# A change to a kernel

A Trainium2 kernel in raw Bass. Each change is traced through the code before it is run; then its result is given, and at the end why.

## The inputs

From the reference program:

~~~python
kernel_name = 'mk_recurrent_d2_jaxref_r8_9f4800'
~~~

The reference program's inputs, by name, type and shape:

~~~text
L0_attn_in_features: float32 [4, 1024, 128]
L0_attn_W_q: float32 [128, 128]
L0_attn_W_k: float32 [128, 128]
L0_attn_W_v: float32 [128, 128]
L0_attn_W_o: float32 [128, 128]
L0_ffn_W1: float32 [512, 128]
L0_ffn_b1: float32 [512]
L0_ffn_W2: float32 [128, 512]
L0_ffn_b2: float32 [128]
L0_ffn_scale: float32 []
L1_attn_Wq: float32 [128, 128]
L1_attn_Wk: float32 [128, 128]
L1_attn_Wv: float32 [128, 128]
L1_attn_Wg: float32 [128, 128]
L1_ffn_router_w: float32 [8, 128]
L1_ffn_router_b: float32 [8]
L1_ffn_fc1_w: float32 [8, 512, 128]
L1_ffn_fc1_b: float32 [8, 512]
L1_ffn_fc2_w: float32 [8, 128, 512]
L1_ffn_fc2_b: float32 [8, 128]
L1_ffn_layer_scale: float32 [8, 128]
~~~

## The kernel

This version passes the check below. Parts that the changes do not touch are left out, as marked.

~~~python
from contextlib import ExitStack
import numpy as np
import concourse.bass as bass
from concourse import mybir
F32 = mybir.dt.float32
BF16 = mybir.dt.bfloat16
I32 = mybir.dt.int32
ALU = mybir.AluOpType
ACT = mybir.ActivationFunctionType
AX = mybir.AxisListType
P = 128
B, S, D = 4, 1024, 128
H, DH = 16, 8
NT = S // P
NTILES = B * NT
HALF = 512
FF = 512
FC = FF // P
QUADS = H // 4
ROWS = 64
# ... lines 21 to 28 left out
SLOT_TILES = -(-CAP // P)
# ... lines 30 to 32 left out
ROW = D + 1
FRONT = [(t, c) for t in range(1, NT) for c in range((t + 3) // 4)]
MASKED = -1.0e30
# ... lines 36 to 43 left out
class Space:
# ... lines 45 to 51 left out
    def sb(self, name, shape, dt=F32):
        return self.stack.enter_context(self.nc.sbuf_tensor(name, shape, dt))
    def psum(self, name):
        return self.stack.enter_context(self.nc.psum_tensor(name, [P, 8, HALF], F32))
# ... lines 56 to 59 left out
def turn(it, i):
    return lambda per, n: (i * per + n if it is None else it * (2 * per) + i * per + n)
def in_register(engine, value):
    return value if isinstance(value, int) else engine.snap(value)
def split_rows(dst, it, rows):
    return [one(dst, it)[:, :, DH * r:DH * r + DH, :].rearrange("a h d s -> (a h) d s") for r in rows]
def project_and_ffn(nc, A):
    with Space(nc) as m:
# ... lines 68 to 75 left out
        scale = m.sb("scaleA", [P, 1])
# ... lines 77 to 84 left out
        terms = m.sb("termsA", [P, 2, 4, HALF])
# ... lines 86 to 92 left out
        hT = m.sb("hTA", [P, FC, HALF])
# ... lines 94 to 109 left out
        with nc.Block() as block:
            @block.sync
            def _(sp):
# ... lines 113 to 115 left out
                for dst, src in consts:
                    sp.dma_start(dst[:], src).then_inc(loaded, 16)
                sp.dma_start(b2[:, :], A["b2"].broadcast_to((P, D))).then_inc(loaded, 16)
                sp.dma_start(scale[:, :], A["scale"].broadcast_to((P, 1))).then_inc(loaded, 16)
                sp.wait_ge(ready, 5)
                for i, n in enumerate(("q0", "k0")):
# ... lines 122 to 125 left out
                def pair(it, last):
# ... lines 127 to 134 left out
                    def store_parts(i, name, part):
                        for j, rows in ((0, q_rows[i]), (1, k_rows[i])):
                            for dst in rows[name]:
                                sp.dma_start(dst, part[:, i, j, :]).then_inc(stored[i], 16)
                    for i in range(2):
# ... lines 140 to 150 left out
                        for half, n in enumerate(("u", "u_all")):
# ... lines 152 to 161 left out
            def _(dve):
# ... lines 163 to 184 left out
                def pair(it, last):
                    for i in range(2):
                        at, ahead = turn(it, i), turn(it, i + 1)
                        def rope(half):
                            c = slice(half * HALF, half * HALF + HALF)
# ... lines 190 to 196 left out
                        nc.vector.tensor_scalar(odd[:, :], xnT[:, i, 2:18:2], scale[:, 0:1], None,
# ... lines 198 to 226 left out
            def _(pool):
# ... lines 228 to 236 left out
                def pair(it, last):
                    for i in range(2):
# ... lines 239 to 241 left out
                        halves = [slice(half * HALF, half * HALF + HALF) for half in range(2)]
                        for half, c in enumerate(halves):
# ... lines 244 to 248 left out
                        for half, c in enumerate(halves):
# ... lines 250 to 253 left out
                        for half, c in enumerate(halves):
# ... lines 255 to 262 left out
            def _(act):
                def columns(at, i, half):
                    act.wait_ge(turned, at(2, half + 1))
                    nc.scalar.copy(xnT[:, i, half * HALF:half * HALF + HALF], ps[:, half, :]).then_inc(xnT_ready, 1)
# ... lines 267 to 270 left out
                def pair(it, last):
                    for i in range(2):
                        at, ahead = turn(it, i), turn(it, i + 1)
                        def first_part(half):
                            c = slice(half * HALF, half * HALF + HALF)
                            act.wait_ge(roped_ready, at(2, half + 3))
                            nc.scalar.copy(hi[:, i, :, c], roped[:, :, c]).then_inc(hi_ready, 1)
                        def second_part(half):
                            c = slice(half * HALF, half * HALF + HALF)
# ... lines 280 to 289 left out
                        for half in range(2):
                            act.wait_ge(v_done, at(2, half + 1))
                            nc.scalar.copy(
                                vaug[:, i, 4 * half:4 * half + 4, :, 0:DH].rearrange("p t h d -> p (t h) d"),
                                ps[:, 6 + half, :].rearrange("p (g d) -> p g d", d=DH)).then_inc(v_kept, 1)
# ... lines 295 to 306 left out
            def _(pe):
# ... lines 308 to 315 left out
                def pair(it, last):
                    for i in range(2):
                        at, ahead = turn(it, i), turn(it, i + 1)
                        def project(half):
                            for j in range(4):
                                ins = nc.tensor.matmul(ps[:, 2 + j, :], w_proj[:, j, :],
                                                       xnT[:, i, half * HALF:half * HALF + HALF], start=True, stop=True)
                            ins.then_inc(projected, 1)
                        def feed_forward(half):
                            for c in range(FC):
                                nc.tensor.matmul(ps[:, 2 + c, :], w1e[:, c * P:c * P + P],
                                                 xnT[:, i, half * HALF:half * HALF + HALF], start=True,
                                                 stop=True).then_inc(h_done, 1)
                            for t in range(4):
                                for c in range(FC):
                                    if t == 0:
                                        pe.wait_ge(gelu_done, at(2 * FC, half * FC + c + 1))
                                    ins = nc.tensor.matmul(ps[:, 6 + half, t * P:t * P + P], hT[:, c, t * P:t * P + P],
                                                           w2e[:, c, :], start=(c == 0), stop=(c == FC - 1))
                            ins.then_inc(u_done, 1)
                        pe.wait_ge(xnT_ready, at(2, 1))
                        project(0)
                        pe.wait_ge(xnT_ready, at(2, 2))
                        for j in range(8):
                            ins = nc.tensor.matmul(ps[:, j // 4, (j % 4) * P:(j % 4) * P + P], pick[:, j, :], xn[:, 0, :],
                                                   start=True, stop=True)
                        ins.then_inc(outer_done, 1)
                        pe.wait_ge(u_ready, at(2, 1))
                        for t in range(NT):
                            ins = nc.tensor.matmul(ps[:, 6 + t // 4, (t % 4) * P:(t % 4) * P + P],
                                                   xnT[:, i, t * P:t * P + P], w_proj[:, 4, :], start=True, stop=True)
                            if t % 4 == 3:
                                ins.then_inc(v_done, 1)
                        pe.wait_ge(terms_ready, at(2, 1))
                        project(1)
                        pe.wait_ge(terms_ready, at(2, 2))
                        pe.wait_ge(w_ready, at(1, 1))
                        pe.wait_ge(v_kept, at(2, 2))
                        feed_forward(0)
                        if not last or i == 0:
                            transposes(ahead)
                        feed_forward(1)
                with pe.Fori(0, B // 2 - 1) as it:
                    pair(it, False)
                pair(B // 2 - 1, True)
def attention(nc, A):
# ... lines 362 to 385 stand in the diff
        st = [ps[:, RING + i, :] for i in range(BANKS)]
        pv = ps[:, 7, :]
        ident = m.sb("identB", [P, P])
        choose, hide, hide_later = (m.sb(n, [P, 2, P], BF16) for n in ("chooseB", "hideB", "hide_laterB"))
# ... lines 390 to 396 stand in the diff
        loaded, emptied, slots_cleared = m.sem("constB"), m.sem("emptiedB"), m.sem("slots_clearedB")
        in_loaded = [m.sem(f"in_loadedB{s}") for s in range(QUADS)]
        st_done, exp_done, pv_done = (m.sem(n) for n in ("st_doneB", "exp_doneB", "pv_doneB"))
        out_kept, out_stored = m.sem("out_keptB"), [m.sem(f"out_storedB{c}") for c in range(2)]
        max_done, max_read, combined, neg_hi = (m.sem(n) for n in ("max_doneB", "max_readB", "combinedB", "neg_hiB"))
        neg_placed = [m.sem(f"neg_placedB{p}") for p in range(2)]
        LOADS, PLACED, STORED = 16 * 5, 16 * 2, 16 * 4
        half = [slice(ROWS * i, ROWS * i + ROWS0) for i in range(2)]
        full_half = [slice(ROWS * i, ROWS * i + ROWS) for i in range(2)]
        with nc.Block() as block:
            @block.sync
            def _(sp):
                def load(x):
                    b, s = divmod(x, QUADS)
                    for i in range(2):
                        heads = slice(4 * s + i, 4 * s + 4, 2)
                        for dst, src in ((q, A["q0"]), (k, A["k0"])):
                            sp.dma_start(dst[half[i], s, :, :], src[b, heads].rearrange("h r s -> r h s")).then_inc(in_loaded[s], 16)
                    sp.dma_start(v[:, s, :, :], A["v0"][b].rearrange("p (t f) -> p t f", t=NT)[
                        :, :, s * 4 * VW:(s + 1) * 4 * VW]).then_inc(in_loaded[s], 16)
                def place(x):
                    for part in range(2):
                        sp.dma_start(q[AUG + part:AUG + part + ROWS + 1:ROWS, x % QUADS, :, :],
                                     neg[:, x % 2, part, :]).then_inc(neg_placed[x % 2], 16)
                def store(x, c):
                    b, s = divmod(x, QUADS)
                    sp.wait_ge(out_kept, 2 * x + c + 1)
                    for hq in range(4):
                        sp.dma_start(A["o0"][b, 4 * s + hq, :, c * HALF:(c + 1) * HALF],
                                     out[VW * hq:VW * hq + 2 * DH, c, :]).then_inc(out_stored[c], 16)
                load(0)
                for dst, src in ((ident, "ident"), (choose, "choose"), (hide, "hide"), (hide_later, "hide_later")):
                    sp.dma_start(dst[:], A[src]).then_inc(loaded, 16)
                for x in range(1, QUADS):
                    load(x)
                sp.wait_ge(max_read, place_of[0, None] + 1)
                place(0)
                sp.wait_ge(emptied, 2)
                for e in range(NE):
                    sp.dma_start(A["slot_x"][e * SLOTS:(e + 1) * SLOTS, :].rearrange("(t p) c -> p t c", p=P),
                                 empty[:, :, :]).then_inc(slots_cleared, 16)
                for g in range(2 * NTILES // 4):
                    sp.dma_start(A["back"][g * 4 * P:(g + 1) * 4 * P, :].rearrange("(t p) c -> p t c", p=P),
                                 empty[:, 0:4, 0:D]).then_inc(slots_cleared, 16)
                for x in range(NQ):
                    store(x, 0)
                    if x + 1 < NQ:
                        sp.wait_ge(max_read, place_of[x + 1, None] + 1)
                        place(x + 1)
                    store(x, 1)
                    if x + QUADS < NQ:
                        sp.wait_ge(pv_done, SLOTS_B * (x + 1))
                        load(x + QUADS)
                for c in range(2):
                    sp.wait_ge(out_stored[c], STORED * NQ)
                sp.wait_ge(slots_cleared, 16 * (NE + 2 * NTILES // 4))
            @block.vector
            def _(dve):
                for n, (x, g) in enumerate(order):
                    if n == AHEAD:
                        nc.vector.memset(empty[:, :, 0:D], 0.0).then_inc(emptied, 1)
                        nc.vector.memset(empty[:, :, D], float(2 * N)).then_inc(emptied, 1)
                    par = x % 2
                    dve.wait_ge(max_done, n + 1)
                    if g is None:
                        turned = mxb[n % RING][0:32, 0:P]
                        if x >= 2:
                            dve.wait_ge(neg_placed[par], PLACED * (x // 2))
                        nc.vector.tensor_scalar(neg[:, par, 0, :], turned, -1.0, None, ALU.mult).then_inc(neg_hi, 1)
                        dve.wait_ge(neg_hi, x + 1)
# ... lines 467 to 476 stand in the diff
            @block.scalar
            def _(act):
                def keep(x, c):
                    act.wait_ge(pv_done, SLOTS_B * x + (4 if c == 0 else SLOTS_B))
                    if x:
# ... lines 482 to 500 stand in the diff
            def _(pe):
                def turn_over(x):
                    n = place_of[x, None]
                    pe.wait_ge(max_read, n - RING + 1)
                    pe.wait_ge(combined, x + 1)
                    nc.tensor.transpose(mxb[n % RING][0:32, 0:P], mx[:, x % 2, :, :, :].rearrange("p a b t -> p (a b t)"),
                                        ident[:, :]).then_inc(max_done, 1)
# ... lines 508 to 590 stand in the diff
                    products(*y)
def between_layers(nc, A):
    with Space(nc) as m:
        ps = m.psum("psC")
        ident = m.sb("identC", [P, P])
        tables = m.sb("tablesC", [P, 4, S])
        w_out = m.sb("w_outC", [P, D])
        w_proj = m.sb("w_projC", [P, 4, P])
        w_vg = m.sb("w_vgC", [P, 2, P])
        w_router, b_router = m.sb("w_routerC", [P, NE]), m.sb("b_routerC", [P, NE])
        same_head = m.sb("same_headC", [P, P])
        eps, power = m.sb("epsC", [P, NT]), m.sb("powC", [P, NT])
        den, rden = m.sb("denC", [P, B, P]), m.sb("rdenC", [P, B, P])
        oT, scale = m.sb("oTC", [P, S]), m.sb("scaleC", [P, S])
        x, u, gate = m.sb("xC", [P, NT, D]), m.sb("uC", [P, NT, D]), m.sb("gateC", [P, NT, D])
        headT = m.sb("headTC", [P, S])
        x1 = m.sb("x1C", [P, NT, D])
        stat, mom = m.sb("statC", [P, NT, 6]), m.sb("momC", [P, NT, 2])
        held = m.sb("heldC", [P, 1])
        var, rstd = m.sb("varC", [P, NT]), m.sb("rstdC", [P, NT])
        xn, xnT = m.sb("xnC", [P, NT, D]), m.sb("xnTC", [P, 2, S])
        terms = m.sb("termsC", [P, 2, 4, HALF])
        roped, rest = m.sb("ropedC", [P, 2, S]), m.sb("restC", [P, 2, S])
        hi, mid, lo = (m.sb(n, [P, 2, 2, S], BF16) for n in ("hiC", "midC", "loC"))
        v, gate1 = m.sb("vC", [P, 2, NT, D]), m.sb("gate1C", [P, 2, NT, D])
        logits = m.sb("logitsC", [P, 2, NT, NE])
        k_tok = m.sb("k_tokC", [P, NT, P])
        chunk_state = m.sb("chunk_stateC", [P, NT, P])
        state = m.sb("stateC", [P, NT, P])
        inter = m.sb("interC", [P, 2, S])
        names = ("first_const const init den_loaded rden_ready rden_stored in_loaded gated head_ready s_done x1_half x1_ready stats "
                 "moments var_ready rstd_ready xn_ready turned xnT_ready projected vg_done v_kept g_kept router_done "
                 "logits_ready terms_ready roped_ready hi_ready rest_ready mid_ready lo_ready k_turned k_kept chunk_done "
                 "chunk_ready state_ready inter_done inter_kept x1_stored").split()
        g = {n: m.sem(n + "C") for n in names}
        stored = [m.sem(f"storedC{i}") for i in range(2)]
        first_consts = [(ident, "ident"), (w_out, "w_outT")]
        consts = [(w_proj, "w_proj1"), (w_router, "w_routerT"), (w_vg, "w_vg1"), (tables, "tables1"), (same_head, "same_head")]
        STORES = 12 + 4
        LOADS = 16 * 4
        halves = [slice(half * HALF, half * HALF + HALF) for half in range(2)]
        fours = [slice(4 * half, 4 * half + 4) for half in range(2)]
        with nc.Block() as block:
            @block.sync
            def _(sp):
                by_token = lambda ap: ap.rearrange("a (t p) c -> p (a t) c", p=P)
                def sources(batch):
                    at = bass.ds(batch, 1)
                    return ((oT[:, :], A["o0"][at][:, :, 0:DH, :].rearrange("a h r s -> (a h) r s")),
                            (scale[:, :], A["rden"][at].rearrange("a h s -> (a h) s")[:, None, :].broadcast_to((H, DH, S))),
                            (x[:, :, :], by_token(A["x"][at])), (u[:, :, :], by_token(A["u"][1:B + 1][at])))
                def load(batch_sources):
                    for dst, src in batch_sources:
                        sp.dma_start(dst, src).then_inc(g["in_loaded"], 16)
                for b in range(B):
                    sp.dma_start(den[:, b, :], A["o0"][b, :, DH, :].rearrange("h (c i) -> h c i", i=P)).then_inc(g["den_loaded"], 16)
# ... lines 647 to 650 left out
                for dst, src in first_consts:
                    sp.dma_start(dst[:], A[src]).then_inc(g["first_const"], 16)
# ... lines 653 to 658 left out
                for dst, src in consts:
                    sp.dma_start(dst[:], A[src]).then_inc(g["const"], 16)
# ... lines 661 to 667 left out
                def pair(it, last):
# ... lines 669 to 682 left out
                    def store_parts(i, name, part):
                        for j, rows in ((0, q_rows[i]), (1, k_rows[i])):
                            for dst in rows[name]:
                                sp.dma_start(dst, part[:, i, j, :]).then_inc(stored[i], 16)
# ... lines 687 to 715 left out
            def _(dve):
# ... lines 717 to 726 left out
                def heads(at):
                    dve.wait_ge(g["in_loaded"], at(LOADS, LOADS))
                    for half, c in enumerate(halves):
                        nc.vector.tensor_tensor(headT[:, c], oT[:, c], scale[:, c], ALU.mult).then_inc(g["head_ready"], 1)
                def residual(at):
                    dve.wait_ge(g["gated"], at(1, 1))
                    dve.wait_ge(g["x1_stored"], at(32, 1))
                    for half, t4 in enumerate(fours):
# ... lines 735 to 737 left out
                    for half, t4 in enumerate(fours):
# ... lines 739 to 753 left out
                first = turn(None, 0)
                heads(first)
                residual(first)
                normalise(first)
                dve.wait_ge(g["const"], 16 * (len(consts) + 1))
                def pair(it, last):
                    for i in range(2):
# ... lines 761 to 768 left out
                        if not last or i == 0:
                            heads(ahead)
# ... lines 771 to 779 left out
                        for half, t4 in enumerate(fours):
# ... lines 781 to 796 left out
            def _(pool):
# ... lines 798 to 805 left out
                def pair(it, last):
                    for i in range(2):
# ... lines 808 to 816 left out
                        for half, c in enumerate(halves):
# ... lines 818 to 823 left out
                        for half, c in enumerate(halves):
# ... lines 825 to 832 left out
            def _(act):
# ... lines 834 to 841 left out
                def pair(it, last):
                    for i in range(2):
# ... lines 844 to 855 left out
                        for half, t4 in enumerate(fours):
# ... lines 857 to 860 left out
                        for half, t4 in enumerate(fours):
# ... lines 862 to 880 left out
            def _(pe):
                def place(bank, t):
                    return ps[:, bank + t // 4, (t % 4) * P:(t % 4) * P + P]
# ... lines 884 to 958 left out
def routing(nc, A, m, counts):
    TK = 2 * NTILES
    before, ones_b = m.sb("beforeR", [P, P], BF16), m.sb("onesR", [P, P], BF16)
# ... lines 962 to 968 left out
    at = m.sb("atR", [P, 2, NTILES, NE])
    first = m.sb("firstR", [P, 2, NTILES])
    chosen = m.sb("chosenR", [P, 2, NTILES, NE])
    both, winv = m.sb("bothR", [P, NTILES]), m.sb("winvR", [P, NTILES])
# ... lines 973 to 979 left out
    index = m.sb("indexR", [P, 2, NTILES], I32)
# ... lines 981 to 987 left out
    def load(sp):
        for dst, src in ((before, A["before"]), (rank, A["rank"].broadcast_to((P, NE)))):
            sp.dma_start(dst[:, :], src).then_inc(loaded, 16)
        sp.dma_start(L[:, :, :].rearrange("p (b t) e -> p b (t e)", b=B),
                     A["logits"].rearrange("b p f -> p b f")).then_inc(loaded, 16)
    def store(sp):
        sp.wait_ge(routed, 2)
        for b in range(B):
            for kk in range(2):
                sp.dma_start(A["index"][b, :, kk * NT:kk * NT + NT], index[:, kk, b * NT:b * NT + NT]).then_inc(stored, 16)
                sp.dma_start(A["weight"][b, :, kk * NT:kk * NT + NT], weight[:, kk, b * NT:b * NT + NT]).then_inc(stored, 16)
    def exponentials(act):
        act.wait_ge(shifted, 1)
        nc.scalar.activation(e[:, :, :], z[:, :, :], ACT.Exp).then_inc(exped, 1)
# ... lines 1002 to 1007 left out
    def choose(dve):
        V = nc.vector
        link, _ = linker(dve, step, 0)
# ... lines 1011 to 1013 left out
        link(V.tensor_reduce(top[:, :], L[:, :, :], AX.X, ALU.max))
        V.tensor_tensor(z[:, :, :], L[:, :, :], spread(top), ALU.subtract).then_inc(shifted, 1)
        dve.wait_ge(exped, 1)
        link(V.tensor_reduce(total[:, :], e[:, :, :], AX.X, ALU.add))
# ... lines 1018 to 1020 left out
        for kk in range(2):
            link(V.tensor_reduce(best[:, kk, :], p[kk][:, :, :], AX.X, ALU.max))
            link(V.tensor_tensor(at[:, kk], p[kk][:, :, :], spread(best[:, kk, :]), ALU.is_equal))
            link(V.tensor_tensor(at[:, kk], at[:, kk], ranks, ALU.mult))
            link(V.tensor_reduce(first[:, kk, :], at[:, kk], AX.X, ALU.max))
            link(V.tensor_tensor(chosen[:, kk], at[:, kk], spread(first[:, kk, :]), ALU.is_equal))
            if kk == 0:
                link(V.scalar_tensor_tensor(p[1][:, :, :], chosen[:, 0], -2.0, p[0][:, :, :], ALU.mult, ALU.add))
        link(V.tensor_tensor(both[:, :], best[:, 0, :], best[:, 1, :], ALU.add))
        link(V.tensor_scalar(both[:, :], both[:, :], TOP_EPS, None, ALU.add))
        link(V.reciprocal(winv[:, :], both[:, :]))
# ... lines 1032 to 1044 left out
        link(V.tensor_reduce(own[:, :], pos[:, :, :], AX.X, ALU.add))
        flat2 = [a[:, :, :].rearrange("p k t -> p (k t)") for a in (valid, first, w, weight, index)]
# ... lines 1047 to 1052 left out
    return load, store, exponentials, count_tokens, choose, stored
def retention(nc, A):
    units = [(hq, t, c) for t, c in FRONT for hq in range(4)]
    PER_TILE = len(units) // NT
    of_width = {w: [g for g, (hq, t, c) in enumerate(units) if min(HALF, P * t - HALF * c) == w] for w in range(P, HALF + 1, P)}
    plan = [("dve", 2 * P), ("act", 3 * P), ("dve", HALF), ("act", HALF), ("dve", P)]
    order, engine_of = [], []
    for _ in range(NT):
        for e, w in plan:
            order.append(of_width[w].pop(0))
            engine_of.append(e)
    place_of = [engine_of[:n].count(engine_of[n]) for n in range(len(units))]
    MINE = {e: engine_of.count(e) for e in ("act", "dve")}
    DEEP, DEEP_ABS = 4, 16
    LAG = 2
    VCOLS = 4 * DH + VW - DH
    with Space(nc) as m:
# ... lines 1070 to 1073 left out
        causal = m.sb("causalD", [P, P])
# ... lines 1075 to 1077 left out
        kept, absd = m.sb("keptD", [P, DEEP, 4 * P]), m.sb("absD", [P, DEEP_ABS, 4 * P])
        sums = m.sb("sumsD", [P, QUADS, len(units)])
        out, diag = m.sb("outD", [P, 2, HALF]), m.sb("diagD", [P, 2, HALF])
        x, index = m.sb("xD", [P, 2, NT, ROW]), m.sb("indexD", [P, 2 * NT], I32)
        token = m.sb("tokenD", [P, 2 * NT])
        load_logits, store_routes, exponentials, count_tokens, choose, routes_stored = routing(nc, A, m, (po, pd))
# ... lines 1084 to 1086 left out
        pt_done, sums_done, masked, abs_done, pv_done = (m.sem(n) for n in ("pt_doneD", "sums_doneD", "maskedD", "abs_doneD", "pv_doneD"))
# ... lines 1088 to 1093 left out
        def sum_unit(eng, name, it, s, i):
            g, n = order[i], MINE[name] * s + place_of[i]
            eng.wait_ge(unit_done[name], it * (MINE[name] * QUADS) + n + 1)
            hq, t, c = units[g]
            w = min(HALF, P * t - HALF * c)
            return rows[name][n % 2][:, 0:w], sums[:, s, g:g + 1]
        with nc.Block() as block:
            @block.sync
            def _(sp):
                load_logits(sp)
                sp.dma_start(causal[:, :], A["causal"]).then_inc(loaded, 16)
                def load(s, qd, kd, vd):
                    for h in range(4):
                        r = slice(ROWS * (h % 2), ROWS * (h % 2) + AUG)
                        sp.dma_start(q[r, s, h, :], qd[:, 4 * s + h].rearrange("a r s -> (a r) s")).then_inc(in_loaded[s], 16)
                        sp.dma_start(k[r, s, h // 2, :], kd[:, 4 * s + h].rearrange("a r s -> (a r) s")).then_inc(in_loaded[s], 16)
                    n = min(VCOLS, D - 4 * DH * s)
                    sp.dma_start(v[:, s, :, 0:n], vd.rearrange("a (t p) c -> p (a t) c", p=P)[
                        :, :, 4 * DH * s:4 * DH * s + n]).then_inc(in_loaded[s], 16)
# ... lines 1113 to 1118 left out
                def batch(it, ahead):
# ... lines 1120 to 1124 left out
                    for s in range(QUADS):
                        for c in range(2):
                            sp.wait_ge(out_kept, kept_at[2 * s + c])
                            for hq in range(4):
                                sp.dma_start(od[:, 4 * s + hq, :, c * HALF:(c + 1) * HALF].rearrange("a r s -> (a r) s"),
                                             out[VW * hq:VW * hq + DH, c, :]).then_inc(out_stored[c], 16)
# ... lines 1131 to 1147 left out
            def _(dve):
# ... lines 1149 to 1151 left out
                choose(dve)
# ... lines 1153 to 1157 left out
                with dve.Fori(0, B) as it:
                    for s in range(QUADS):
                        for t in range(NT):
# ... lines 1161 to 1163 left out
                            for i in range(PER_TILE * t, PER_TILE * t + PER_TILE):
                                if i == PER_TILE * t + 0:
                                    dve.wait_ge(pt_done, it * (NT * QUADS) + n + 1)
                                    dve.wait_ge(pv_done, it * (NT * QUADS) + n + 1)
                                    nc.vector.tensor_tensor(kept[:, t % DEEP, :].rearrange("p (a b i) -> p a b i", a=2, b=2), pt[t % 2],
                                                            causal[:, None, None, :].broadcast_to((P, 2, 2, P)), ALU.mult).then_inc(masked, 1)
                                if engine_of[i] == "dve":
                                    src, dst = sum_unit(dve, "dve", it, s, i)
                                    nc.vector.tensor_reduce(dst, src, AX.X, ALU.add,
                                                            apply_absolute_value=True).then_inc(unit_read["dve"], 1)
            @block.gpsimd
            def _(pool):
# ... lines 1176 to 1181 left out
                with pool.Fori(0, B) as it:
# ... lines 1183 to 1185 left out
                    for dst, src in ((index, "index"), (token, "token")):
                        pool.dma_start(dst[:, :], one(A[src], it).rearrange("a p k -> (a p) k")).then_inc(x_loaded, 16)
# ... lines 1188 to 1193 left out
                    for kk in range(2):
                        for t in range(NT):
                            pool.indirect_dma_start(
                                A["slot_x"], bass.IndirectOffsetOnAxis(ap=index[:, kk * NT + t:kk * NT + t + 1], axis=0),
# ... lines 1198 to 1201 left out
            def _(act):
                exponentials(act)
                act.sem_inc(pv_done, DEEP)
                act.sem_inc(out_kept, 1)
                act.sem_inc(sums_kept, 1)
                with act.Fori(0, B) as it:
                    def absolute(n):
                        act.wait_ge(masked, it * (NT * QUADS) + n + 1)
                        nc.scalar.activation(absd[:, n % DEEP_ABS, :], kept[:, n % DEEP, :], ACT.Abs).then_inc(abs_done, 1)
                    def keep_outputs(e):
                        act.wait_ge(pv_done, it * (NT * QUADS) + 4 * (e + 1) + DEEP)
# ... lines 1213 to 1218 left out
                    for s in range(QUADS):
                        for t in range(NT):
# ... lines 1221 to 1223 left out
                            for i in range(PER_TILE * t, PER_TILE * t + PER_TILE):
                                if engine_of[i] == "act":
                                    src, dst = sum_unit(act, "act", it, s, i)
                                    nc.scalar.activation(src, src, ACT.Abs, accum_out=dst).then_inc(unit_read["act"], 1)
# ... lines 1228 to 1239 left out
            def _(pe):
                pe.wait_ge(q_cleared, 2)
                count_tokens(pe)
                with pe.Fori(0, B) as it:
                    def inside(s, t):
# ... lines 1245 to 1249 left out
                        for hq in range(4):
                            ins = nc.tensor.matmul(po[VW * hq:VW * hq + VW, c], v[:, s, t, DH * hq:DH * hq + VW],
                                                   kept[:, t % DEEP, hq * P:hq * P + P], start=True, stop=True)
                        ins.then_inc(pv_done, 1)
# ... lines 1254 to 1275 left out
                    waiting = []
                    diagonal(0, 0)
                    for s in range(QUADS):
                        for t in range(NT):
                            for i in range(PER_TILE * t, PER_TILE * t + PER_TILE):
                                hq, tq, c = units[order[i]]
                                e = engine_of[i]
                                w = min(HALF, P * tq - HALF * c)
# ... lines 1284 to 1286 left out
                                nc.tensor.matmul(rows[e][n % 2][:, 0:w], q[:, s, hq, tq * P:tq * P + P],
                                                 k[:, s, hq // 2, HALF * c:HALF * c + w], start=True,
# ... lines 1289 to 1291 left out
                            waiting.append((s, t))
                            if len(waiting) > LAG:
                                inside(*waiting.pop(0))
                    for n in waiting:
# ... lines 1296 to 1300 left out
def experts(nc, A, ret_kept, x1_kept):
    PART = SLOTS // 2
    U = 10
    with Space(nc) as m:
        ps = m.psum("psE")
        ident = m.sb("identE", [P, P])
        x, to = m.sb("xE", [P, 2, SLOT_TILES, ROW]), m.sb("toE", [P, 2, SLOT_TILES], I32)
# ... lines 1308 to 1314 left out
        sums = m.sb("sumsE", [P, QUADS, U, 4])
# ... lines 1316 to 1332 left out
        with nc.Block() as block:
            @block.sync
            def _(sp):
                sp.dma_start(ident[:, :], A["ident"]).then_inc(loaded, 16)
                def load(i, src):
                    xd, f1, f2, c1, c2, l = src
                    for dst, s in ((x[:, i], xd), (fc1[:, i, :], f1), (fc2[:, i], f2), (b1[:, i, :], c1), (b2[:, i, :], c2),
                                   (ls[:, i, :], l)):
                        sp.dma_start(dst, s).then_inc(in_loaded[i], 16)
# ... lines 1342 to 1347 left out
                def load_retention(sel):
                    for dst, src in (
# ... lines 1350 to 1352 left out
                        sp.dma_start(dst, src).then_inc(ret_loaded, 16)
                def load_sums_and_gate(sel):
                    for dst, src in (
                            (sums[:, :, :, :].rearrange("p q u h -> p q (u h)"), sel(A["sums"]).rearrange("a q p u -> p (a q) u")),
                            (gate[:, :, :], sel(A["g1"]).rearrange("a (t p) c -> p (a t) c", p=P))):
                        sp.dma_start(dst, src).then_inc(ret_loaded, 16)
# ... lines 1359 to 1389 left out
            def _(pool):
                with pool.Fori(0, NE // 2) as it:
                    all_sent = pool.snap(it * SENT + SENT)
                    for i in range(2):
                        pool.wait_ge(z_ready, it * 2 + i + 1)
                        pool.sem_inc(step_pool, 1)
                        for t in range(SLOT_TILES):
                            pool.indirect_dma_start(A["back"], bass.IndirectOffsetOnAxis(ap=to[:, i, t:t + 1], axis=0),
# ... lines 1398 to 1402 left out
            def _(pe):
# ... lines 1404 to 1433 left out
            def _(act):
# ... lines 1435 to 1447 left out
            def _(dve):
# ... lines 1449 to 1453 left out
                with dve.Fori(0, NE // 2) as it:
                    link, count = linker(dve, step, it * STEPS)
                    def expert(i):
# ... lines 1457 to 1462 left out
                        V.tensor_copy(to[:, i, :], x[:, i, :, D])
# ... lines 1464 to 1471 left out
                    for c in range(2):
                        for t in range(1 + 4 * c, NT):
                            u = FRONT.index((t, c))
# ... lines 1475 to 1479 left out
                    for b in range(2):
                        t4 = slice(4 * b, 4 * b + 4)
                        ins = V.tensor_tensor(ret[:, t4, :].rearrange("p t (h d) -> p (t h) d", d=DH),
                                              ps[:, 4 + b, :].rearrange("p (g d) -> p g d", d=DH),
                                              rden[:, t4, :].rearrange("p t h -> p (t h)")[:, :, None].broadcast_to((P, 4 * H, DH)),
# ... lines 1485 to 1487 left out
                    link(V.tensor_reduce(ms[:, :], sq[:, :, :].rearrange("p t (h d) -> p (t h) d", d=DH), AX.X, ALU.add))
                    V.tensor_scalar(ms[:, :], ms[:, :], 1.0 / DH, RMS_EPS, ALU.mult, ALU.add).then_inc(ms_ready, 1)
# ... lines 1490 to 1495 left out
                    r3 = ret[:, :, :].rearrange("p t (h d) -> p (t h) d", d=DH)
                    link(V.tensor_tensor(r3, r3, rms[:, :, None].broadcast_to((P, NT * H, DH)), ALU.mult))
                    dve.wait_ge(ret_stored, it * 16 + 1)
                    V.tensor_tensor(gated[:, :, :], ret[:, :, :], gate[:, :, :], ALU.mult).then_inc(gated_ready, 1)
                    assert count[0] == STEPS
                    dve.wait_ge(y_done, it * 2 + 2)
                    expert(1)
def finish(nc, A, ret, x1):
    with Space(nc) as m:
        weight = m.sb("weightF", [P, 2, 2 * NT])
        rows = m.sb("rowsF", [P, 2, 2, NT, D])
        first, moe, gate = (m.sb(n, [P, 2, NT, D]) for n in ("firstF", "moeF", "gateF"))
# ... lines 1508 to 1512 left out
        with nc.Block() as block:
            @block.sync
            def _(sp):
# ... lines 1516 to 1530 left out
            def _(act):
# ... lines 1532 to 1535 left out
            def _(dve):
                V = nc.vector
                def weigh(b):
# ... lines 1539 to 1542 left out
                    for t in range(NT):
                        V.tensor_scalar(first[:, i, t, :], rows[:, i, 0, t, :], weight[:, i, t:t + 1], None,
                                        ALU.mult).then_inc(first_ready, 1)
                    for t in range(NT):
                        dve.wait_ge(first_ready, NT * b + t + 1)
                        ins = V.scalar_tensor_tensor(moe[:, i, t, :], rows[:, i, 1, t, :], weight[:, i, NT + t:NT + t + 1],
                                                     first[:, i, t, :], ALU.mult, ALU.add)
# ... lines 1550 to 1572 left out
def constants():
# ... lines 1574 to 1576 left out
    d = np.arange(DH)
    sign = np.where(d % 2 == 0, -1.0, 1.0)
    ang0 = np.minimum(i, 255)[:, None] * (10000.0 ** (-2.0 * (d // 2) / DH))[None, :]
    rows = lambda a: np.tile(a.T, (H, 1))
    ang1 = i[:, None] * np.repeat(1.0 / 10000.0 ** np.linspace(0.0, 1.0, DH // 2), 2)[None, :]
    decay = np.log(1.0 - 2.0 ** (-5.0 - np.arange(H, dtype=f)))
    norm = 1.0 / np.sqrt(np.cumsum(np.exp(decay[:, None] * i[None, :]), axis=1))
    qs = np.repeat(np.exp(decay[:, None] * i) * norm, DH, axis=0)
    ks = np.repeat(np.exp(-decay[:, None] * i) * D ** -0.5, DH, axis=0)
# ... lines 1586 to 1590 left out
    row = p[:, None, None] % ROWS + ROWS * np.arange(2)[None, :, None]
    choose = np.where(p[None, None, :] == row, 1.0, 0.0)
    hide = np.where(p[None, None, :] > row, MASKED, 0.0)
    hide_later = np.where(p[None, None, :] < row, MASKED, 0.0)
    return {
        "ident": np.eye(P, dtype=np.float32), "identb": np.eye(P).astype(bf16),
        "choose": choose.astype(bf16), "hide": hide.astype(bf16),
        "hide_later": hide_later.astype(bf16),
# ... lines 1599 to 1601 left out
        "same_head": (p[:, None] // DH == p[None, :] // DH).astype(np.float32),
        "causal": (p[None, :] >= p[:, None]).astype(np.float32),
# ... lines 1604 to 1608 left out
def layouts(inp):
# ... lines 1610 to 1615 left out
    return {
# ... lines 1617 to 1620 left out
        "scale": t["L0_ffn_scale"].reshape(1, 1),
# ... lines 1622 to 1629 left out
SCRATCH = {
    "q0": ([B, H, ROWS0, S], BF16), "k0": ([B, H, ROWS0, S], BF16), "v0": ([B, P, NT * H * VW], F32),
    "u": ([B + 1, S, D], F32), "o0": ([B, H, 2 * DH, S], F32), "rden": ([B, H, S], F32),
# ... lines 1633 to 1635 left out
    "o1": ([B, H, DH, S], F32), "diag": ([B, QUADS, NT, 4 * P], F32), "sums": ([B, QUADS, P, 40], F32), "ret": ([B, S, D], F32),
    "index": ([B, P, 2 * NT], I32), "weight": ([B, P, 2 * NT], F32),
# ... lines 1638 to 1653 left out
~~~

## The check

Each version is built for the chip and then run in the instruction-level simulator with its race detector on. The run must end, and the outputs must be finite and agree with the reference within bounds. A version can fail by a data race, a semaphore race, a deadlock, NaN or inf, wrong values, a read of memory that it has not written, or a refusal by the build. The simulator fills memory that was never written with NaN and refuses most reads of bytes that still belong to an earlier tile.

## Change 1, to the kernel above

~~~diff
--- before.py
+++ after.py
@@ -362,24 +362,38 @@
     NQ = B * QUADS
     slots = [(0, 0), (0, 3), (0, 1), (0, 2), (1, 0), (1, 7), (1, 1), (1, 6), (1, 2), (1, 5), (1, 3), (1, 4)]
     tiles = [(4, 0), (6, 1), (5, 0), (7, 1), (3, 0), (0, 0), (2, 0), (1, 0), (6, 0), (4, 1), (7, 0), (5, 1)]
-    units = [(hq ^ 1, t, c) for t, c in tiles for hq in range(4)]
-    SLOTS_B, HEADS_B = len(slots), 4 * len(slots)
+    def packs(w):
+        if w == P:
+            return [(0, 2, 1, 3)]
+        if w == 2 * P:
+            return [(0, 2), (1, 3)]
+        return [(hq,) for hq in range(4)]
+    def max_width(t, c):
+        return min(HALF, P * (t + 1) - HALF * c)
+    def slot_width(j):
+        c, jt = slots[j]
+        return HALF * (c + 1) - max(HALF * c, P * jt)
+    units = [(tuple(hq ^ 1 for hq in heads), t, c) for t, c in tiles for heads in packs(max_width(t, c))]
+    steps = [(j, heads) for j in range(len(slots)) for heads in packs(slot_width(j))]
+    assert [max_width(t, c) for _, t, c in units[16:] + units[:16]] == [slot_width(j) for j, _ in steps]
+    UNITS, SLOTS_B = len(units), len(slots)
+    first_step = [min(n for n, (j, _) in enumerate(steps) if j == jj) for jj in range(SLOTS_B)]
+    last_step = [max(n for n, (j, _) in enumerate(steps) if j == jj) for jj in range(SLOTS_B)]
     AHEAD, DELAY = 16, 4
     RING, BANKS = 4, 3
-    LAG, DEEP = 2, 4
+    LAG, DEEP = 5, 16
     def stream(x):
         first = [(x + 2, g) for g in range(AHEAD)]
-        after = [(x + 1, g) for g in range(AHEAD, len(units))] + first[:DELAY] + [(x + 1, None)] + first[DELAY:]
+        after = [(x + 1, g) for g in range(AHEAD, UNITS)] + first[:DELAY] + [(x + 1, None)] + first[DELAY:]
         return [u for u in after if u[0] < NQ]
     prologue = [(0, g) for g in range(AHEAD)] + stream(-1)
     order = prologue + [u for x in range(NQ) for u in stream(x)]
     place_of = {u: n for n, u in enumerate(order)}
-    def width(g):
-        hq, t, c = units[g]
-        return min(HALF, P * (t + 1) - HALF * c)
-    def slot_width(j):
-        c, jt = slots[j]
-        return HALF * (c + 1) - max(HALF * c, P * jt)
+    def offset(heads, hq, w):
+        return heads.index(hq) * w if len(heads) < 4 else (hq % 2 * 2 + hq // 2) * w
+    def read_up_to(n):
+        x, r = divmod(n, UNITS)
+        return SLOTS_B * x + steps[r][0] + 1
     with Space(nc) as m:
         ps = m.psum("psB")
         mxb = [ps[:, i, :] for i in range(RING)]
@@ -390,7 +404,7 @@
         empty = m.sb("emptyB", [P, SLOT_TILES, ROW])
         q, k = m.sb("qB", [P, QUADS, 2, S], BF16), m.sb("kB", [P, QUADS, 2, S], BF16)
         v = m.sb("vB", [P, QUADS, NT, 4 * VW])
-        probs = m.sb("probsB", [P, 4 * DEEP, HALF])
+        probs = m.sb("probsB", [P, DEEP, HALF])
         out = m.sb("outB", [P, 2, HALF])
         mx, mx2 = m.sb("mxB", [P, 2, 2, 2, NT]), m.sb("mx2B", [P, 2, 2, 2, NT // 2])
         neg = m.sb("negB", [32, 2, 2, P], BF16)
@@ -467,10 +481,19 @@
                         nc.vector.scalar_tensor_tensor(neg[:, par, 1, :], turned, -1.0, neg[:, par, 0, :], ALU.mult,
                                                        ALU.subtract).then_inc(max_read, 1)
                         continue
-                    hq, t, c = units[g]
-                    dst = mx[:, par, hq % 2, hq // 2, t:t + 1] if c == 0 else mx2[:, par, hq % 2, hq // 2, t - 4:t - 3]
-                    nc.vector.tensor_reduce(dst, mxb[n % RING][:, 0:width(g)], AX.X, ALU.max).then_inc(max_read, 1)
-                    if g == len(units) - 1:
+                    heads, t, c = units[g]
+                    w = max_width(t, c)
+                    table, col = (mx, t) if c == 0 else (mx2, t - 4)
+                    if len(heads) == 1:
+                        dst, src = table[:, par, heads[0] % 2, heads[0] // 2, col:col + 1], mxb[n % RING][:, 0:w]
+                    elif len(heads) == 2:
+                        dst = table[:, par, heads[0] % 2, :, col]
+                        src = mxb[n % RING].rearrange("p (a w) -> p a w", w=w)
+                    else:
+                        dst = table[:, par, :, :, col]
+                        src = mxb[n % RING].rearrange("p (a b w) -> p a b w", b=2, w=w)
+                    nc.vector.tensor_reduce(dst, src, AX.X, ALU.max).then_inc(max_read, 1)
+                    if g == UNITS - 1:
                         dve.wait_ge(max_read, n + 1)
                         nc.vector.tensor_tensor(mx[:, par, :, :, 4:8], mx[:, par, :, :, 4:8], mx2[:, par, :, :, :],
                                                 ALU.max).then_inc(combined, 1)
@@ -482,19 +505,17 @@
                         act.wait_ge(out_stored[c], STORED * x)
                     nc.scalar.copy(out[:, c, :], pv).then_inc(out_kept, 1)
                 for x in range(NQ):
-                    for j in range(SLOTS_B):
-                        y = SLOTS_B * x + j
-                        w = slot_width(j)
-                        if y >= DEEP:
-                            act.wait_ge(pv_done, y - DEEP + 1)
-                        for hq in range(4):
-                            n = 4 * y + hq
-                            act.wait_ge(st_done, n + 1)
-                            nc.scalar.activation(probs[:, n % (4 * DEEP), 0:w], st[n % BANKS][:, 0:w], ACT.Exp,
-                                                 scale=DH ** -0.5).then_inc(exp_done, 1)
-                        if j == 3 + LAG:
+                    for e, (j, heads) in enumerate(steps):
+                        n = UNITS * x + e
+                        w = slot_width(j) * len(heads)
+                        if n >= DEEP:
+                            act.wait_ge(pv_done, read_up_to(n - DEEP))
+                        act.wait_ge(st_done, n + 1)
+                        nc.scalar.activation(probs[:, n % DEEP, 0:w], st[n % BANKS][:, 0:w], ACT.Exp,
+                                             scale=DH ** -0.5).then_inc(exp_done, 1)
+                        if e == last_step[3] + LAG + 3:
                             keep(x, 0)
-                        if j == LAG - 1 and x:
+                        if e == LAG + 2 and x:
                             keep(x - 1, 1)
                 keep(NQ - 1, 1)
             @block.tensor
@@ -508,83 +529,94 @@
                 def for_maximum(x, g):
                     n = place_of[x, g]
                     s = x % QUADS
-                    hq, t, c = units[g]
-                    r, w = hq % 2, width(g)
+                    heads, t, c = units[g]
+                    w = max_width(t, c)
                     if n >= RING:
                         pe.wait_ge(max_read, n - RING + 1)
                     if g == 0:
                         pe.wait_ge(in_loaded[s], LOADS * (x // QUADS + 1))
                     bank = mxb[n % RING]
-                    ins = nc.tensor.matmul(bank[:, 0:w], q[half[r], s, hq // 2, t * P:t * P + P],
-                                           k[half[r], s, hq // 2, HALF * c:HALF * c + w], start=True, stop=(c < t // 4))
-                    def causal(part):
-                        return nc.tensor.matmul(bank[:, w - P + ROWS * part:w], choose[full_half[r], part, :],
-                                                hide[full_half[r], part, ROWS * part:P], start=False, stop=(part == 1))
-                    if c < t // 4:
-                        ins.then_inc(max_done, 1)
-                        return None
-                    return causal
-                def for_products(x, j, hq):
+                    def score(i):
+                        hq = heads[i]
+                        r, to = hq % 2, offset(heads, hq, w)
+                        ins = nc.tensor.matmul(bank[:, to:to + w], q[half[r], s, hq // 2, t * P:t * P + P],
+                                               k[half[r], s, hq // 2, HALF * c:HALF * c + w], start=True, stop=(c < t // 4))
+                        if c < t // 4:
+                            ins.then_inc(max_done, 1)
+                    def causal(i, part):
+                        r, to = heads[i] % 2, offset(heads, heads[i], w) + w
+                        ins = nc.tensor.matmul(bank[:, to - P + ROWS * part:to], choose[full_half[r], part, :],
+                                               hide[full_half[r], part, ROWS * part:P], start=False, stop=(part == 1))
+                        if part == 1 and i == len(heads) - 1:
+                            ins.then_inc(max_done, 1)
+                    return len(heads), score, None if c < t // 4 else causal
+                def for_products(x, e):
+                    j, heads = steps[e]
                     c, jt = slots[j]
-                    s, r = x % QUADS, hq % 2
+                    s = x % QUADS
                     i0 = max(HALF * c, P * jt)
                     w = slot_width(j)
-                    n = 4 * (SLOTS_B * x + j) + hq
+                    n = UNITS * x + e
                     if n >= BANKS:
                         pe.wait_ge(exp_done, n - BANKS + 1)
                     bank = st[n % BANKS]
-                    ins = nc.tensor.matmul(bank[:, 0:w], k[half[r], s, hq // 2, jt * P:jt * P + P],
-                                           q[half[r], s, hq // 2, i0:i0 + w], start=True, stop=(jt < 4 * c))
-                    def causal(part):
-                        return nc.tensor.matmul(bank[:, 0:ROWS * (part + 1)], choose[full_half[r], part, :],
-                                                hide_later[full_half[r], part, 0:ROWS * (part + 1)], start=False, stop=(part == 1))
-                    if jt < 4 * c:
-                        ins.then_inc(st_done, 1)
-                        return None
-                    return causal
-                def hide_both(score, maximum):
-                    if score:
-                        score(0)
-                    if maximum:
-                        maximum(0)
-                    if score:
-                        score(1).then_inc(st_done, 1)
-                    if maximum:
-                        maximum(1).then_inc(max_done, 1)
+                    def score(i):
+                        hq = heads[i]
+                        r, to = hq % 2, offset(heads, hq, w)
+                        ins = nc.tensor.matmul(bank[:, to:to + w], k[half[r], s, hq // 2, jt * P:jt * P + P],
+                                               q[half[r], s, hq // 2, i0:i0 + w], start=True, stop=(jt < 4 * c))
+                        if jt < 4 * c:
+                            ins.then_inc(st_done, 1)
+                    def causal(i, part):
+                        r, to = heads[i] % 2, offset(heads, heads[i], w)
+                        ins = nc.tensor.matmul(bank[:, to:to + ROWS * (part + 1)], choose[full_half[r], part, :],
+                                               hide_later[full_half[r], part, 0:ROWS * (part + 1)], start=False,
+                                               stop=(part == 1))
+                        if part == 1 and i == len(heads) - 1:
+                            ins.then_inc(st_done, 1)
+                    return len(heads), score, None if jt < 4 * c else causal
+                def side_by_side(*both):
+                    for i in range(both[0][0]):
+                        for _, score, _ in both:
+                            score(i)
+                        for part in range(2):
+                            for _, _, causal in both:
+                                if causal:
+                                    causal(i, part)
                 def products(x, j):
                     c, jt = slots[j]
                     s = x % QUADS
-                    y = SLOTS_B * x + j
                     w = slot_width(j)
-                    pe.wait_ge(exp_done, 4 * y + 4)
+                    pe.wait_ge(exp_done, UNITS * x + last_step[j] + 1)
                     if jt == 0 and x + c:
                         pe.wait_ge(out_kept, 2 * x + c)
                     for hq in range(4):
-                        i, hp = hq % 2, hq // 2
+                        at, heads = next((e, heads) for e, (jj, heads) in enumerate(steps) if jj == j and hq in heads)
+                        to = offset(heads, hq, w)
                         ins = nc.tensor.matmul(pv[VW * hq:VW * hq + VW, HALF - w:HALF], v[:, s, jt, VW * hq:VW * hq + VW],
-                                               probs[:, 4 * (y % DEEP) + hq, 0:w], start=(jt == 0), stop=(j in (3, SLOTS_B - 1)),
-                                               skip_group_check=True)
+                                               probs[:, (UNITS * x + at) % DEEP, to:to + w], start=(jt == 0),
+                                               stop=(j in (3, SLOTS_B - 1)), skip_group_check=True)
                     ins.then_inc(pv_done, 1)
                 pe.wait_ge(loaded, 64)
                 for x, g in prologue:
                     if g is None:
                         turn_over(x)
                     else:
-                        hide_both(None, for_maximum(x, g))
+                        side_by_side(for_maximum(x, g))
                 waiting = []
                 for x in range(NQ):
                     todo = stream(x)
                     pe.wait_ge(neg_placed[x % 2], PLACED * (x // 2 + 1))
-                    for j in range(SLOTS_B):
-                        for hq in range(4):
-                            score, maximum = for_products(x, j, hq), None
-                            if todo and todo[0][1] is None:
-                                turn_over(todo.pop(0)[0])
-                            if todo:
-                                maximum = for_maximum(*todo.pop(0))
-                            hide_both(score, maximum)
-                        waiting.append((x, j))
-                        if len(waiting) > LAG:
+                    for e, (j, heads) in enumerate(steps):
+                        both = [for_products(x, e)]
+                        if todo and todo[0][1] is None:
+                            turn_over(todo.pop(0)[0])
+                        if todo:
+                            both.append(for_maximum(*todo.pop(0)))
+                        side_by_side(*both)
+                        if e == last_step[j]:
+                            waiting.append((x, j))
+                        if waiting and UNITS * waiting[0][0] + last_step[waiting[0][1]] + LAG <= UNITS * x + e:
                             products(*waiting.pop(0))
                     assert not todo
                 for y in waiting:
~~~

### Trace

1. Hunks in diff order.
 - Setup: `packs`, `units` of head tuples, new `steps`, `UNITS`, `first_step`, `last_step`; `LAG, DEEP` go from 2, 4 to 5, 16; `offset` and `read_up_to` are new.
 - Memory: `probs` goes from `[P, 4 * DEEP, HALF]` to `[P, DEEP, HALF]`.
 - Vector: one `tensor_reduce` handles 1, 2 or 4 heads, from `mxb` into `mx` or `mx2`.
 - Scalar: one `ACT.Exp` per step; the `pv_done` wait and the places of `keep` change.
 - Tensor: `for_maximum` and `for_products` pack heads in one bank; `side_by_side` replaces `hide_both`; `products` has new indices; the loop and the lag rule change.

2. Counts. Tile widths in order are 512, 384, 512, 512, 512, 128, 384, 256, 512, 128, 512, 256. Their packs are 4,4,4,4,4,1,4,2,4,1,4,2, so `UNITS` = 38. Slot widths are 512, 128, 384, 256, 512, 128, 512, 256, 512, 384, 512, 512, also 38 steps. `units[16:]` starts at tile (3,0): 512, 128, 384, 256, 512, 128, 512, 256, then 512, 384, 512, 512. The assertion holds. `probs` is 16 rows of 512 both before and after.

3. Are both callbacks of `side_by_side` equally long? `stream(x)` gives 22 units (x+1, 16..37), four of x+2, the None, then twelve. At e=26 the None is popped by `turn_over` and unit 4 of x+2 follows. Unit and step therefore stay paired as the assertion requires. For x=14 the x+2 units are filtered, so at e=22 the None is popped and `if todo:` is false. For x=15 `todo` is empty. `assert not todo` holds.

4. Packed maxima. For w=128 the heads are (1,3,0,2), and `(hq % 2 * 2 + hq // 2) * w` gives 256, 384, 0, 128. The source view `(a b w)` has a = hq%2 and b = hq//2, which matches `table[:, par, :, :, col]`. For w=256 the heads are (1,3) or (0,2), at 0 and 256; the destination `table[:, par, heads[0] % 2, :, col]` runs over hq//2. Shapes are [P,2,2,128] to [P,2,2] and [P,2,256] to [P,2]. There is one PSUM input, an fp32 SBUF output, and no partition step in a later dimension. The operands are legal. All t = 0..7 of `mx` and 4..7 of `mx2` are still written before `combined`, whose `dve.wait_ge(max_read, n + 1)` covers the last reduction.

5. Does a second `start=True` in the same bank damage the first head? The Trainium skill's PSUM page says that `first_mm` clears bits for the whole bank and written quadrants, not data. `side_by_side` finishes score 0 and both its causal parts before score 1. Nothing accumulates into head 0 afterwards. Each causal part lands on columns whose bits its own score just set. For scores it covers `to:to+64` and `to:to+128`; for maxima `to-128:to` and `to-64:to` after `to` has had w added. The masks fall on the right diagonal block, and values survive.

6. Increment counts. Every packed maximum is a diagonal tile: (0,0), (1,0), (4,1), (5,1). Every packed slot is too: (0,3), (0,2), (1,7), (1,6). Their sole increment is at `part == 1 and i == len(heads) - 1`. Non-diagonal units have a single head and one increment. So `max_done` rises once per place and `st_done` once per step. Matmuls complete in program order, so the last one's increment covers the packed bank.

7. Different row tiles in one bank? In the w=128 score pack, heads 0 and 2 use partitions from 0, and heads 1 and 3 from 64. At i=1 the score's causal part 1 writes 128 columns of bank A from row tile 0. The maximum's part 1 writes 64 columns of bank B from row tile 64, then score(2) writes bank A from row tile 64. Score(2) could begin while the first is still streaming. The prologue has the direct neighbour: head 3's causal part, then head 0's score, same bank. The PSUM page warns that TensorE writes from different row tiles must not overlap in a bank, and no semaphore stands between them. The w=256 packs stay in one row tile, and the old code never mixed them in a bank. This is a real chip hazard. Columns are disjoint and both writes sit on one engine, so no byte is raced; whether the race detector models row-tile overlap is not settled by the printed lines. It remains open.

8. Score bank reuse and probabilities. Step n waits `exp_done` ≥ n-2, so Exp n-3 has read the same bank of three. Exp covers `slot_width(j) * len(heads)`: 512 for both pack kinds, all written. `products` waits `UNITS * x + last_step[j] + 1`, then reads `(UNITS * x + at) % DEEP` at the offset of the head. For slot 1 head 1, at=4 and to=256, matching the score. For slot 3 head 3, at=10 and to=256 also match.

9. Is a `probs` row overwritten early? `read_up_to(n - DEEP)` counts slots through the one containing step n-16. At n=16 that is slot 0, `pv_done` ≥ 1. At n=38, step 22 is in slot 8, needing 9. Products are appended in slot order, so the count identifies the finished slot. The reuse is closed.

10. Deadlock. `last_step` is 3,4,8,10,14,15,19,21,25,29,33,37. With LAG 5, products are issued after steps 8,9,13,15,19,20,24,26,30,34, then e=0 and e=4 of the next x. None collide. Exp m waits on a slot ending by m-13, whose product is issued by m-8, while PE at m-8 needs only Exp m-11. There is no cycle.

11. The `keep` places. `keep(x, 0)` comes after Exp 18 and needs `pv_done` 12x+4, issued at step 15. Product slot 4 at step 19 waits `out_kept` 2x+1; step 18 was issued before it, so Scalar reaches the copy. `keep(x - 1, 1)` comes after Exp 7 and needs 12x, issued at step 4; slot 0 of x is issued at step 8. Both orders close. At the end two products remain, flushed by `for y in waiting`, then `keep(NQ - 1, 1)` runs.

12. Sync and turning. PE reaches the None of x+1 at step 26 (at step 22 for x=14), after `out_kept` 2x+1 can be met, so `place(x + 1)` precedes the wait on `neg_placed` at the next x. PE issues the last unit before the None (five places before it, one place for the last quad), and Vector reduces that unit before it needs the None, so `combined` can be met. `load(x + QUADS)` follows `pv_done` 12(x+1), after every score of x has completed.

13. Weighing. Counts, offsets, masks, buffer reuse and waits all close. The riskiest access is score(2) of a four-head pack, in the bank just written from the other row tile. For values it closes by `causal(i, part)` finishing each head first and by the in-order last increment; for chip concurrency it does not close. The forecast is a pass, with a bank conflict as the one substantial alternative.

Verdict before the run: it passes the check (chance of passing: 66 in 100).

### Result

The version failed with a data race.

~~~text
PsumBankConflict: PSUM bank conflict (core 0): PE WRITE(psB) and the earlier PE WRITE(psB) both use PSUM bank 0, partitions 0-31, and nothing orders them: the earlier instruction is PE instruction #338 and engine PE is only synchronized with PE instructions through #323. PSUM collision: two Tensor Engine matmuls from different row tiles (stationary operands at SBUF partitions 64 and 0, tiling mode 64x128) write the same PSUM bank quadrant (partitions 0-127 and 0-127) without ordering. The PE array runs different row tiles of one tiling mode concurrently; on trn2 this is NRT error 1004 (PSUM_COLLISION) at 4 or more fp32 columns per matmul and silently wrong sums at 1-2 columns.
Prior Instruction I-4703 :  PE Matmult out=[dt.float32@psB_set+448:[[4096, 128], [1, 64]]] in=[dt.bfloat16@hideB_set+16576:[[256, 64], [1, 64]], dt.bfloat16@chooseB_set+16512:[[256, 64], [1, 128]]] start_tensor_calc=False stop_tensor_calc=True tile_size=(64, 128) tile_position=(64, 0) 
Current Instruction I-4704 :  PE Matmult out=[dt.float32@psB_set:[[4096, 128], [1, 128]]] in=[dt.bfloat16@kB_set:[[8192, 50], [1, 128]], dt.bfloat16@qB_set:[[8192, 50], [1, 128]]] start_tensor_calc=True stop_tensor_calc=False tile_size=(64, 128) tile_position=(0, 0) 
  Fi
~~~

## Trying a fix

Step 7 found it. Prior I-4703 (#338) is head 3's last causal part, columns 448 to 511 from row tile 64; current I-4704 is head 0's score, columns 0 to 127 from row tile 0. Both write bank 0, with PE synchronized only through #323.

~~~diff
--- before.py
+++ after.py
@@ -415,4 +415,5 @@
         max_done, max_read, combined, neg_hi = (m.sem(n) for n in ("max_doneB", "max_readB", "combinedB", "neg_hiB"))
         neg_placed = [m.sem(f"neg_placedB{p}") for p in range(2)]
+        tile_done = m.sem("tile_doneB")
         LOADS, PLACED, STORED = 16 * 5, 16 * 2, 16 * 4
         half = [slice(ROWS * i, ROWS * i + ROWS0) for i in range(2)]
@@ -550,4 +551,5 @@
                         if part == 1 and i == len(heads) - 1:
                             ins.then_inc(max_done, 1)
+                        return ins
                     return len(heads), score, None if c < t // 4 else causal
                 def for_products(x, e):
@@ -575,7 +577,11 @@
                         if part == 1 and i == len(heads) - 1:
                             ins.then_inc(st_done, 1)
+                        return ins
                     return len(heads), score, None if jt < 4 * c else causal
+                tiles_left = [0]
                 def side_by_side(*both):
                     for i in range(both[0][0]):
+                        if i == 2:
+                            pe.wait_ge(tile_done, tiles_left[0])
                         for _, score, _ in both:
                             score(i)
@@ -583,5 +589,8 @@
                             for _, _, causal in both:
                                 if causal:
-                                    causal(i, part)
+                                    ins = causal(i, part)
+                                    if part == 1 and i == 1 and both[0][0] == 4:
+                                        ins.then_inc(tile_done, 1)
+                                        tiles_left[0] += 1
                 def products(x, j):
                     c, jt = slots[j]
~~~

Only four-head diagonal packs cross row tiles inside a bank, always between i=1 and i=2. Each bank's last matmul of the first row tile now increments `tile_done`, and PE waits for every increment issued so far, so the wait cannot deadlock. Those matmuls carry no other increment. Later users of a bank already wait for its reader. The risks are one more semaphore and a second fault hidden behind this early prologue stop; both look small. Chance of passing: 84 in 100.

The patched version stopped with an error in the simulator.

~~~text
RuntimeError: Attempt to update semaphore #128 in_loadedF1 but uncleared and last updated by aug_storedA
~~~

### A second try, on top of the first

The first try's cause stands: no bank conflict is reported, and the run now stops at a semaphore of `finish`, `in_loadedF1`. The fault is a side effect of the patch. The added `m.sem("tile_doneB")` in `attention` likely moves every later allocation by one, so `in_loadedF1` falls on #128, last updated as `aug_storedA` and not cleared. The allocator in `Space` is left out, so that arithmetic rests on the message. The repair must order the row tiles without another semaphore. `loaded` serves: its four DMAs add 16 each, its only wait is PE's `pe.wait_ge(loaded, 64)`, and that wait precedes the prologue. PE can then add one per bank at i=1 and wait at i=2 for 64 plus all increments issued, so each increment is counted or ordered after the wait.

~~~diff
--- before.py
+++ after.py
@@ -415,5 +415,4 @@
         max_done, max_read, combined, neg_hi = (m.sem(n) for n in ("max_doneB", "max_readB", "combinedB", "neg_hiB"))
         neg_placed = [m.sem(f"neg_placedB{p}") for p in range(2)]
-        tile_done = m.sem("tile_doneB")
         LOADS, PLACED, STORED = 16 * 5, 16 * 2, 16 * 4
         half = [slice(ROWS * i, ROWS * i + ROWS0) for i in range(2)]
@@ -579,9 +578,9 @@
                         return ins
                     return len(heads), score, None if jt < 4 * c else causal
-                tiles_left = [0]
+                tiles_left = [64]
                 def side_by_side(*both):
                     for i in range(both[0][0]):
                         if i == 2:
-                            pe.wait_ge(tile_done, tiles_left[0])
+                            pe.wait_ge(loaded, tiles_left[0])
                         for _, score, _ in both:
                             score(i)
@@ -591,5 +590,5 @@
                                     ins = causal(i, part)
                                     if part == 1 and i == 1 and both[0][0] == 4:
-                                        ins.then_inc(tile_done, 1)
+                                        ins.then_inc(loaded, 1)
                                         tiles_left[0] += 1
                 def products(x, j):
~~~

The number of semaphores returns to that of the base kernel, so later spaces should get their former ones. The waits between row tiles stay in the same places, which the last run got past. All 64 DMA increments land before PE adds its own, and at most 64 more follow, two per four-head head-quad step over 16 quads. The remaining risk is an objection to a semaphore raised by both DMAs and PE, or a fault in a later function. Chance of passing: 86 in 100.

The patched version passed the check.

The pass confirms the row-tile waits together with no added semaphore; it was not run on a chip. The allocator shift rests on left-out lines and remains a guess. The patch cures the fault and covers score and maximum packs; waiting on both banks' increments is slightly more than each needs. "two per four-head head-quad step" is false in the prologue and last quad: one each; 64 in all holds.

## Why change 1 failed

The deciding rule is in the Trainium skill's PSUM page: TensorE writes from different row tiles must not be in flight together in one bank and quadrant, even at disjoint columns. Before the change each score or maximum bank held one head, hence one row tile, until its reader had finished. The runs bear this out.

A second fault came from the first patch: the reused semaphore #128 was, as the message puts it, uncleared and last updated by `aug_storedA`, so an added allocation can break a later function.

A chip is exposed too: the page measured error 1004 at 4 or more fp32 columns, and these write 64 and 128. This kernel on a chip: not run.

The trace in hindsight. Step 7 found the exact pair and called it a real chip hazard. It then played it down with "Columns are disjoint and both writes sit on one engine, so no byte is raced" and left detector coverage open; step 13 forecast a pass all the same. Disjoint columns are no defence, since the rule goes by bank and quadrant and the check was not limited to overlapping bytes.

Step 13 repeated the slip by closing the access for values through in-order completion, although row tiles run concurrently. Its "waits all close" is false too, since the wait between the row tiles was missing. Step 5 is sound about `has_written` bits but says nothing of collision, so its "values survive" goes too far: colliding writes can give wrong sums.

The counts in steps 2, 3, 8, 9, 10 and 11 hold on recount. The score packs have the same hazard, head 2 to head 1 within `(0, 2, 1, 3)`, likely a further conflict. The patched version keeps both mixes and puts a wait at each crossing.

To carry over. When a change packs several matmuls into one PSUM bank, list each one's operand start partition and tiling mode; if two successive writes to a shared quadrant there come from different row tiles of one tiling mode with no wait or explicit drain between them, forecast a bank conflict even when their columns are disjoint.
